# Mamba selective-scan layer followed by a SwiGLU layer, in chunks

A Trainium2 kernel in raw Bass, and a series of changes to it. Each change is traced through the code, then its result is given.

The kernel runs a Mamba block and a SwiGLU block over chunks of 512 tokens, and each chunk's step has 64 beats, one per pair of state index `n` and channel block `m`. In a beat the Activation engine makes the decay factors in `exp`, Pool makes the inputs in `times_b`, the Vector engine runs `scan` into `h`, and the PE transposes `h` for the weighted sum over states. Around the scan, the tables `FILL_AT`, `READ_AT` and `BEAT` place the projections of the next chunks and the output, normalisation and SwiGLU work of the two previous chunks. The integer MLP weights are cast once, in nine parts, during the first chunk. Each engine has its own program, and explicit semaphores with counts per chunk order every hand-over of a buffer or PSUM bank.

## The inputs

The reference program's inputs, by name, type and shape:

~~~text
L0_attn_x: float32 [4, 2048, 256]
L0_attn_W_in: float32 [256, 1024]
L0_attn_conv_w: float32 [512, 4]
L0_attn_conv_b: float32 [512]
L0_attn_W_x: float32 [512, 48]
L0_attn_W_dt: float32 [16, 512]
L0_attn_b_dt: float32 [512]
L0_attn_A_log: float32 [512, 16]
L0_attn_D: float32 [512]
L0_attn_W_out: float32 [512, 256]
L0_ffn_w_gate: int32 [768, 256]
L0_ffn_w_up: int32 [768, 256]
L0_ffn_w_down: int32 [256, 768]
~~~

## The kernel

This version passes the check below. Parts that the changes do not touch are left out, as marked.

~~~python
from contextlib import ExitStack
import numpy as np
import concourse.bass as bass
from concourse import mybir
F32 = mybir.dt.float32
F32R = mybir.dt.float32r
F16 = mybir.dt.float16
I32 = mybir.dt.int32
ALU = mybir.AluOpType
ACT = mybir.ActivationFunctionType
P = 128
T = 512
TT = T // P
KCONV = 4
HALO = KCONV - 1
LN_EPS = 1e-5
W_SCALE = 1.0 / 127.0
EXP_SET = "natural_log_exp_and_others"
SILU_SET = "silu_and_others"
FILL_AT = {"xin2": (2, 2), "xin3": (5, 7), "yt0": (6,), "yt1": (9,), "conv0": (10,), "o0": (10, 10, 13, 13),
           "o1": (13, 13, 14, 14), "conv1": (14,), "o2": (17, 17, 17, 18), "o3": (18, 18, 18, 18), "conv2": (19,),
           "res0": (20, 20), "res1": (23, 24), "x1t0": (26,), "conv3": (26,), "x1t1": (28,), "res2": (31, 31),
# ... lines 23 to 28 left out
FILLS = list(FILL_AT)
FRONT = ("xin", "conv", "res", "dtb", "ct", "dt")
BANK = {"xin2": 1, "xin3": 0, "yt0": 1, "yt1": 1, "conv0": 0, "o0": 1, "o1": 0, "conv1": 1, "o2": 1, "o3": 0,
# ... lines 32 to 35 left out
F_FILLS = sorted((name for name in FILLS if name.rstrip("0123456789") in FRONT), key=lambda name: FILL_AT[name][-1])
K_FILLS = sorted((name for name in FILLS if name not in F_FILLS), key=lambda name: FILL_AT[name][-1])
NK = len(K_FILLS)
K_AT = {name: n for n, name in enumerate(K_FILLS)}
FILL_BANKS = 2
EARLY_FILL = {"xin0": (0, 0), "xin1": (1, 3), "xin2": (5, 5), "xin3": (7, 7), "conv0": (4,), "conv1": (8,),
              "conv2": (14,), "conv3": (21,)}
EARLY_READ = {"xin0": 1, "xin1": 4, "xin2": 8, "xin3": 9, "conv0": 5.5, "conv1": 10, "conv2": 15, "conv3": 23}
UPPER = LOWER = 2
TURN_AT, WEIGH_AT, ADD_AT, BACK_AT = (4, 4, 6, 7), (5, 7), (5, 7), (7, 9)
GT = 4
READ_AT = {"xin0": -6.5, "conv0": 13.5, "res0": 25, "xin1": 2, "conv1": 16, "res1": 26, "xin2": 4.5, "conv2": 23,
           "res2": 32.5, "xin3": 9, "conv3": 28.5, "res3": 35, "dtb": 45, "ct": 47, "dt0": 48.5, "dt1": 50.5,
           "dt2": 52, "dt3": 54, "yt0": 8, "yt1": 10, "o0": 13.5, "o1": 14.5, "o2": 19, "o3": 19, "x1t0": 27.5,
           "x1t1": 29.5, "gate0": 36, "up0": 45.5, "gate1": 37, "up1": 45.5, "gate2": 38.5, "up2": 45.5,
           "gate3": 39.5, "up3": 48, "gate4": 40, "up4": 48, "gate5": 41, "up5": 50, "down0": 54, "down1": 59.5,
           "down2": 61.5, "down3": 63}
BEAT = {"soft exp": [48.5, 51, 56.5, 56.5], "soft ln": [49, 51.5, 57, 59.5], "add u": [52, 55, 60, 63],
        "times u": [53, 56, 63, 63], "x1 cut": [29, 35], "x1 low": [30.5, 31.5], "y upper": [5.5, 6.5],
        "times z": [8, 11, 13, 17], "mean": [21, 64], "rstd": [22, 79], "shift": [24, 90],
        "square": [(21, 21, 21, 21), (64, 65, 67, 76)], "norm": [(25, 26, 26, 26), (94, 100, 104, 104)],
        "halo": -23.5, "silu uz": [31, 32.5], "silu gate": [43.5, 45]}
FIRST_FILLS = ["xin0", "xin1", "xin2", "xin3", "conv2", "conv0", "conv1", "conv3", "dtb", "dt0", "dt1", "ct", "dt2", "dt3"]
FIRST_RES = ["o0", "o1", "o2", "o3"]
FIRST_CONVS = [2, 0, 1, 3]
DIAGONAL = FIRST_CONVS[0]
WARM = 20
CAST_AT = (12, 13, 14, 15, 18, 19, 36, 38, 40)
WEIGHT_PARTS = len(CAST_AT)
FIRST_AT = {name: n for n, name in enumerate(FIRST_FILLS)}
FIRST_BANKS = FILL_BANKS + 4
assert sorted(FIRST_FILLS + ["res0", "res1", "res2", "res3"]) == sorted(F_FILLS)
STORE_AT = max(int(BEAT["norm"][1][-1]) + 1 - 64, 0)
AHEAD = 2
DBU = 4
HOLD = (0, 3)
SILUS = sorted(int(BEAT[name][0]) for name in ("silu uz", "silu gate"))
# ... lines 73 to 77 left out
AFTER_SILU = [start + AHEAD + 1 for start in SILUS]
HELD = {start + 1 + HOLD[n]: start + AHEAD for n, start in enumerate(SILUS) if HOLD[n]}
assert all(last < product < 64 and product - last <= DBU for product, last in HELD.items())
SLOTS = (0, 0.5)
def due(names, beat):
    return [name for name in names if READ_AT[name] == beat]
def fill_at(c, name):
    return EARLY_FILL[name] if c == 1 and name in EARLY_FILL else FILL_AT[name]
def read_at(c, name):
    return EARLY_READ[name] if c == 1 and name in EARLY_READ else READ_AT[name]
def halo_at(c):
    return max(BEAT["halo"], 0) if c == 1 else BEAT["halo"]
def fronts(i, beat, chunks):
    return [(c, beat + 64 * (i + 1 - c)) for c in (i + 1, i + 2) if c < chunks]
def state_due(at, i, beat):
    n, off = divmod(beat - at, 4)
    if off:
        return None
    return (i, n) if n >= 0 else (i - 1, n + 16)
def in_steps(at, beat, first, last):
    return not (first if beat < at else last)
def rows_due(kind, which, beat):
    return [t for t, at in enumerate(BEAT[kind][which]) if at == beat]
def tiles_due(kind, beat):
    return [n for n, at in enumerate(BEAT[kind]) if at == beat]
def mamba_swiglu(nc, x, x_t, w_in, conv_w, conv_b, w_x, w_dt, b_dt, a_log, d_skip, w_out, w_gate_t, w_up_t,
                 w_down_t, out):
    rows, DM = x.shape
    DI = w_out.shape[0]
    NS = a_log.shape[1]
    R = w_dt.shape[0]
    HID = w_down_t.shape[0]
    SEQ = 2048
    NCH = rows // T
    PER_SEQ = SEQ // T
    KK, DB, HB = DM // P, DI // P, HID // P
    NH = NS * DB
    NUP, NLOW = NS * UPPER, NS * LOWER
    NSUM = (NS - 1) * LOWER
    HALF = UPPER * P
    DP = DB // 2
    PIECE = 2
    NB = NS // PIECE
    SLIDE = PER_SEQ * NS // 2 - 1
# ... lines 122 to 124 left out
    XB, XC = 32, 64
    XD = P
    GROUP = P // KCONV
    GROUPS = P // GROUP
# ... lines 129 to 131 left out
    b_rows = nc.dram_tensor("b_rows", [2, NS, T], F32, kind="Internal").ap()
    with ExitStack() as ctx:
        def sb(name, shape, dt=F32):
            return ctx.enter_context(nc.sbuf_tensor(name, shape, dt))
        def bank(name):
            return ctx.enter_context(nc.psum_tensor(name, [P, T], F32))
        def sem(name):
            return ctx.enter_context(nc.semaphore(name))
# ... lines 140 to 152 left out
        ident = sb("ident", [P, P])
        xt_s = sb("xt_s", [P, KK, T])
        xin = sb("xin", [P, DB, HALO + T + HALO])
        xs = sb("xs", [P, GROUPS, T])
        u = sb("u", [P, 2, DB, T])
        z = sb("z", [P, 2, DB, T])
        delta = sb("delta", [P, 2, DB, T])
        du = sb("du", [P, 2, DB, T])
        xd = sb("xd", [XD, T])
        ct = sb("ct", [P, 2, TT, NS])
        brep = sb("brep", [P, 2, PIECE, T])
        dbu = sb("dbu", [P, DBU, T])
        da_ahead = sb("da_ahead", [P, AHEAD, T])
        h = sb("h", [P, 2, DB, T + SLIDE])
        acc = sb("acc", [P, 2, LOWER, DI])
# ... lines 168 to 197 left out
        res_raw, conv_raw, u_ready, z_ready = sem("res_raw"), sem("conv_raw"), sem("u_ready"), sem("z_ready")
        first_res_ready, first_res_raw = sem("first_res_ready"), sem("first_res_raw")
        first_b_ready, rows_set = sem("first_b_ready"), sem("rows_set")
        xd_ready, ct_ready, dt_abs = sem("xd_ready"), sem("ct_ready"), sem("dt_abs")
        dt_exp, dt_ln = sem("dt_exp"), sem("dt_ln")
        relu_ready = sem("relu_ready")
        delta_ready, du_ready, b_written = sem("delta_ready"), sem("du_ready"), sem("b_written")
        b_loaded = [sem(f"b_loaded{n}") for n in range(2)]
        xr_loaded = [sem(f"xr_loaded{n}") for n in range(2)]
        kp_ready, diag_ready = sem("kp_ready"), sem("diag_ready")
        lower_done, res1_done = sem("lower_done"), sem("res1_done")
        upper_copied, lower_copied = sem("upper_copied"), sem("lower_copied")
        high_cut, high_ready, low_ready = sem("high_cut"), sem("high_ready"), sem("low_ready")
        gate_raw, gate_ready, hid_ready = sem("gate_raw"), sem("gate_ready"), sem("hid_ready")
        res2_done = sem("res2_done")
        mean_ready, sq_done = [[sem(f"{name}{n}") for n in range(2)] for name in ("mean_ready", "sq_done")]
        rstd_step, nmr_ready = [[sem(f"{name}{n}") for n in range(2)] for name in ("rstd_step", "nmr_ready")]
        tail_filled, y_tile = sem("tail_filled"), sem("y_tile")
        x1_ready = sem("x1_ready")
        o_ready, out_stored = sem("o_ready"), sem("out_stored")
        block = ctx.enter_context(nc.Block())
        def integers(n):
            flat = (kb[:, KK:KK + 3, :].rearrange("p n t -> p (n t)"), z[:, 1, :, :].rearrange("p m t -> p (m t)"))[n]
            return flat[:, 0:KK * HID].rearrange("p (k n) -> p k n", k=KK)
        def row_of_b(n):
            return acc[:, 0, n, 0:P]
        def high16(k):
            return kb[:, HB - KK + k, :].bitcast(F16)[:, 0:T]
        squares = kb[:, HB - 1, :].bitcast(mybir.dt.bfloat16).rearrange("p (t d) -> p t d", t=TT)
        def xt_place(c):
            return kb[:, 0:KK, :] if isinstance(c, int) and c == 1 else xt_s[:, :, :]
        def tap_rows(c, m, rows):
            if isinstance(c, int) and c == 0 and m:
                return h[rows, m // 2, :, 0:T]
            return xs[rows, :, :]
        def after(eng, semaphore, value):
            if not isinstance(value, int) or value > 0:
                eng.wait_ge(semaphore, value)
        def fill_bank(name):
            return fill_banks[BANK[name]]
        def front_bank(c, name):
            if isinstance(c, int) and c == 0:
                return (y_upper + fill_banks + [ht_upper, ht_lower])[FIRST_AT[name] % FIRST_BANKS]
            return fill_bank(name)
        def filled(c, name):
            kind = name.rstrip("0123456789")
            signal = {"xin": xin_filled, "conv": conv_filled, "res": res_filled}.get(kind, dt_filled)
            group = ("dtb", "ct", "dt") if signal is dt_filled else (kind,)
            order = [n for n in (FIRST_FILLS if c == 0 else F_FILLS) if n.rstrip("0123456789") in group]
            return signal, (c - (kind == "res")) * len(order) + order.index(name) + 1
        def ahead(beat):
            for start in SILUS:
                if start < beat <= start + AHEAD:
                    return beat - start - 1
            return None
        spare = da + fill_banks + [ht_upper, ht_lower] + y_upper
        DA0, DA1, FILL0, FILL1, HT0, HT1, TURN, YF = range(8)
        TAIL = {"y2": DA0, "y3": DA1, "o0": FILL1, "o1": HT0, "o2": HT1, "x0": YF, "o3": TURN,
                "g0 0": FILL1, "u0 0": HT0, "x1": DA0, "g0 1": HT1, "u0 1": TURN, "g0 2": DA1, "u0 2": FILL0,
                "g1 0": YF, "u1 0": DA0, "g1 1": FILL1, "u1 1": HT0, "g1 2": HT1, "u1 2": TURN,
                "d0": DA1, "d1": FILL0, "d2": YF, "d3": DA0}
        LAST, LPAR = NCH - 1, (NCH - 1) % 2
        HALFT = T // 2
        NPAIR = HB // 2
        def tail_bank(name):
            return spare[TAIL[name]]
        def wait_tail(eng, name):
            eng.wait_ge(tail_filled, list(TAIL).index(name) + 1)
        def tile(t):
            return slice(t * P, (t + 1) * P)
        def half_of(t):
            return slice(t * HALFT, (t + 1) * HALFT)
        def h_at(c, n):
            return SLIDE - (c % PER_SEQ * (NS // 2) + n // 2)
        def h_times(c, n, m, first, last):
            return h[:, n % 2, m, h_at(c, n) + first:h_at(c, n) + last]
        def h_end(c, n, m):
            return h_times(c, n, m, T - 1, T)
        def tail_high(t):
            return h[:, 0, t, HALFT:T].bitcast(F16).rearrange("p (k t) -> p k t", k=KK)
        def steps(step):
            for i in range(NCH):
                step(i, i % 2)
        @block.sync
        def _(sp):
            def load_xt(c):
                sp.dma_start(xt_place(c), xt_v[:, :, bass.ds(c * T, T)]).then_inc(xt_loaded, 16)
            def tokens(flat, start):
                return flat[bass.ds(start, T * DM)].rearrange("(t p d) -> p t d", p=P, t=TT)
            def load_x(c, par):
                sp.dma_start(xr[:, par, :, :], tokens(x_flat, c * (T * DM))).then_inc(xr_loaded[par], 16)
            def store(c, par):
                sp.wait_ge(o_ready, TT * (c + 1))
                sp.dma_start(tokens(out_flat, c * (T * DM)), xr[:, par, :, :]).then_inc(out_stored, 16)
# ... lines 292 to 299 left out
            def write_b(c):
                for half in range(2):
                    after(sp, b_loaded[half], 8 * NB * (c - 1))
                after(sp, xd_ready, 2 * c + 2)
                sp.dma_start(b_rows[c % 2, :, :], xd[XB:XB + NS, :]).then_inc(b_written, 16)
# ... lines 305 to 332 left out
            load_xt(1)
            sp.dma_start(wout_s[:, :, :], w_out.rearrange("(m p) n -> p m n", p=P)).then_inc(w_loaded, 16)
            for tile, w in ((integers(0), w_gate_t), (integers(1), w_up_t), (wd_s[:, :, :], w_down_t)):
                sp.dma_start(tile.bitcast(I32), w.rearrange("(k p) n -> p k n", p=P)).then_inc(w_loaded, 16)
            write_b(0)
            sp.wait_ge(b_written, 16)
# ... lines 339 to 386 left out
        def _(pe):
# ... lines 388 to 417 left out
            def wait_first(held):
                signal, count = taken(0, held)
                pe.wait_ge(signal, FIRST_CONVS.index(int(held[-1])) + 1 if held[:4] == "conv" else count)
# ... lines 421 to 467 left out
            def dt_proj(c, name, m):
                pe.wait_ge(xd_ready, 2 * c + 2)
                wait_bank(c, name)
                nc.tensor.matmul(front_bank(c, name)[:, :], wdt_s[:, m * P:(m + 1) * P], xd[:, :],
                                 start=True, stop=True).then_inc(dt_filled, 1)
            def turn_sum(c, name, par, pair):
                wait_bank(c, name)
                for k in range(2):
# ... lines 476 to 483 left out
            def turn_onto(dst, block, last):
                return nc.tensor.matmul(dst, lhsT=block, rhs=ident[:, :], is_transpose=True, start=False, stop=last,
                                        skip_group_check=True)
            def skip(bank, par, m, times, begins):
                nc.tensor.matmul(bank[:, m % 2 * HALF:(m % 2 + 1) * HALF], diag_d[:, m, :], u[:, par, m, times],
                                 start=begins, stop=False, skip_group_check=True)
            def out_proj(c, name, t, m):
                pe.wait_ge(upper_done if t < UPPER else lower_done, c * DP + m // 2 + 1)
                if m == 0:
                    wait_bank(c, name)
# ... lines 494 to 515 left out
            def down(c, name, t, n):
                if t == 0:
                    pe.wait_ge(hid_ready, c * HB + n + 1)
                if n == 0:
                    wait_bank(c, name)
# ... lines 521 to 524 left out
            def first_res(name, m, k):
# ... lines 526 to 529 left out
                if k == KK - 1:
                    mm.then_inc(first_res_ready, 1)
            def fill_front(c, name, part):
                kind, n, par = name.rstrip("0123456789"), int(name[-1]) if name[-1].isdigit() else 0, c % 2
                if kind == "xin":
# ... lines 535 to 543 left out
                else:
                    dt_proj(c, name, n)
            def fill_back(c, name, part):
                kind, n, par = name.rstrip("0123456789"), int(name[-1]), c % 2
                if kind == "yt":
                    turn_sum(c, name, par, n)
                elif kind == "o":
                    out_proj(c, name, n, part)
                elif kind == "x1t":
                    turn_x1(c, name, par, n)
                elif kind == "gate":
                    hidden(c, name, wg_s, n, part)
                elif kind == "up":
                    hidden(c, name, wu_s, n, part)
                else:
                    down(c, name, n, part)
# ... lines 560 to 568 left out
                                if at == now:
                                    fill_front(c, name, part)
                    elif i > 0:
                        for part, at in enumerate(FILL_AT[name]):
                            if at == beat:
                                fill_back(i - 1, name, part)
            def turn(bank, i, n, t):
                for m in range(DB):
                    mm = nc.tensor.transpose(bank[:, m * P:(m + 1) * P], h_times(i, n, m, t * P, (t + 1) * P), ident[:, :])
                return mm
            def turn_upper(i, n, k):
                pe.wait_ge(h_ready, i * NH + (n + 1) * DB)
                after(pe, gt_ready, i * NUP + n * UPPER + k)
                turn(ht_upper, i, n, k).then_inc(upper_turned, 1)
            def turn_lower(i, n, k):
                pe.wait_ge(h_ready, i * NH + (n + 1) * DB)
                before = n * LOWER + k - 1
                if 0 <= before < LOWER:
                    pe.wait_ge(acc_begun, i * LOWER + before + 1)
                else:
                    after(pe, acc_done, i * NSUM + max(before - LOWER + 1, 0))
                turn(ht_lower, i, n, UPPER + k).then_inc(lower_turned, 1)
            def turn_back(i, par, n, k):
                if n == 0 and k == 0:
                    after(pe, upper_copied, i * DP)
                pe.wait_ge(gt_ready, i * NUP + n * UPPER + k + 1)
                for m in range(DB):
                    mm = nc.tensor.matmul(y_upper[m // 2][:, (m % 2) * HALF + k * P:(m % 2) * HALF + (k + 1) * P],
                                          lhsT=gt[:, (n * UPPER + k) % GT, m * P:(m + 1) * P], rhs=ident[:, :],
                                          is_transpose=True, start=(n == 0 and k == 0 and m % 2 == 0),
                                          stop=(n == NS - 1 and k == UPPER - 1 and m % 2 == 1),
                                          skip_group_check=True)
                mm.then_inc(gt_back, 1)
                if k == 0 and 0 < n <= DB:
                    skip(y_upper[(n - 1) // 2], par, n - 1, slice(0, HALF), False)
# ... lines 604 to 615 left out
            def first_b(n):
                nc.tensor.matmul(da[n][:, :], row_of_b(n), xd[:, :],
                                 start=True, stop=True).then_inc(first_b_ready, 1)
# ... lines 619 to 645 left out
            pe.wait_ge(xd_ready, 2)
            pe.wait_ge(delta_ready, 1)
            pe.wait_ge(res_loaded, 16)
            def step(i, par):
                first, last = [isinstance(i, int) and i == c for c in (0, NCH - 1)]
                if isinstance(i, int) and i == 1:
                    pe.wait_ge(w_loaded, 16 * 4)
                    pe.wait_ge(w_ready, WEIGHT_PARTS)
                for beat in range(NH):
                    turns(i, par, beat, first, False)
                    fill(i, beat)
            steps(step)
            def tail_skip(name, k):
                for m in range(DB):
                    nc.tensor.matmul(tail_bank(name)[:, tile(m)], diag_d[:, m, :], u[:, LPAR, m, tile(UPPER + k)],
                                     start=(m == 0), stop=False, skip_group_check=True)
# ... lines 662 to 667 left out
            def tail_turn_y(name, k):
                pe.wait_ge(acc_done, NCH * NSUM - (LOWER - 1 - k))
                for m in range(DB):
                    mm = turn_onto(tail_bank(name)[:, tile(m)], acc[:, LPAR, k, tile(m)], m == DB - 1)
                mm.then_inc(tail_filled, 1)
# ... lines 673 to 678 left out
            def tail_turn_x1(name, half):
# ... lines 680 to 684 left out
                mm.then_inc(tail_filled, 1)
            def tail_hidden(name, w, half, pair):
                pe.wait_ge(high_ready, LAST * KK + half + 1)
                pe.wait_ge(low_ready, LAST * KK + half + 1)
# ... lines 689 to 695 left out
            def tail_down(name, t):
                pe.wait_ge(hid_ready, LAST * HB + NPAIR * (t // 2 + 1))
                for n in range(HB):
                    mm = nc.tensor.matmul(tail_bank(name)[:, 0:DM], kb[:, n, tile(t)], wd_s[:, n, :],
                                          start=(n == 0), stop=(n == HB - 1))
                mm.then_inc(tail_filled, 1)
            pe.wait_ge(h_ready, NCH * NH)
            pe.wait_ge(res2_done, NCH * TT)
            for name in TAIL:
# ... lines 705 to 716 left out
                elif kind == "d":
                    pe.wait_ge(gate_raw, LAST * HB + (3, 3, 4, 4)[n])
                    pe.wait_ge(hid_ready, LAST * HB + (3, 3, 4, 4)[n])
                    tail_down(name, n)
                elif n == 0:
                    pe.wait_ge(res1_done, LAST * TT + min(2 + pair * 2, TT))
                    tail_hidden(name, wg_s if kind == "g" else wu_s, n, pair)
                else:
                    if pair:
                        pe.wait_ge(gate_raw, LAST * HB + pair)
                        pe.wait_ge(hid_ready, LAST * HB + pair)
                    tail_hidden(name, wg_s if kind == "g" else wu_s, n, pair)
        @block.scalar
        def _(act):
            def copy(dst, src):
                return nc.scalar.activation(dst, src, ACT.Copy)
            def front(c, par, beat):
                if beat == halo_at(c):
                    start = T + (HALO if c % PER_SEQ == 0 else 0)
                    after(act, xin_ready, c * (DB + 1))
                    copy(xin[:, :, 0:HALO], xin[:, :, start:start + HALO]).then_inc(xin_ready, 1)
                read_front(c, par, [name for name in F_FILLS if read_at(c, name) == beat])
                for m in tiles_due("soft exp", beat):
# ... lines 740 to 742 left out
            def read_front(c, par, names):
                for name in names:
# ... lines 745 to 747 left out
                    if name[:3] == "xin":
                        act.wait_ge(xin_ready, c * (DB + 1) + 1)
                        copy(xin[:, m, HALO:HALO + T], b[:, :]).then_inc(xin_ready, 1)
                    elif name[:3] == "res":
                        if isinstance(c, int) and c == 1 and m == 0:
                            act.wait_ge(w_ready, 6)
                        after(act, lower_done, (c - 2) * DP + m // 2 + 1)
                        copy(z[:, par, m, :], b[:, :]).then_inc(res_raw, 1)
                    elif name[:4] == "conv":
                        if c > 1:
# ... lines 758 to 767 left out
                    else:
                        if c:
                            nc.scalar.activation(du[:, par, m, :], b[:, :], ACT.Relu).then_inc(relu_ready, 1)
                        nc.scalar.activation(delta[:, par, m, :], b[:, :], ACT.Abs).then_inc(dt_abs, 1)
                        if not c:
                            soft_exp(c, par, m)
                            soft_ln(c, par, m)
            def soft_exp(c, par, m):
                act.wait_ge(dt_abs, c * DB + m + 1)
                nc.scalar.activation(delta[:, par, m, :], delta[:, par, m, :], ACT.Exp, scale=-1.0).then_inc(dt_exp, 1)
            def soft_ln(c, par, m):
                act.wait_ge(dt_exp, c * DB + m + 1)
                nc.scalar.activation(delta[:, par, m, :], delta[:, par, m, :], ACT.Ln, bias=1.0).then_inc(dt_ln, 1)
            def silu_u(c, par):
                act.wait_ge(conv_raw, (c + 1) * DB)
                nc.scalar.activation(u[:, par, :, :], u[:, par, :, :], ACT.Silu).then_inc(u_ready, 1)
            def silu_z(c, par):
                act.wait_ge(res_raw, c * DB)
                nc.scalar.activation(z[:, par, :, :], z[:, par, :, :], ACT.Silu).then_inc(z_ready, 1)
            def silu_g(c, half):
                blocks = slice(half * HB // 2, (half + 1) * HB // 2)
                act.wait_ge(gate_raw, c * HB + (half + 1) * HB // 2)
                nc.scalar.activation(kb[:, blocks, :], kb[:, blocks, :], ACT.Silu).then_inc(gate_ready, 1)
            def minus_mean(c, which):
                act.wait_ge((res1_done, res2_done)[which], (c + which + 1) * TT)
                after(act, nmr_ready[which], c)
                nc.scalar.activation(neg_mean[:, which, :], row_sum[:, which, :], ACT.Copy, scale=-1.0 / DM)\
                    .then_inc(mean_ready[which], 1)
            def square(c, par, which, t):
                act.wait_ge(mean_ready[which], c + 1)
                nc.scalar.activation(squares[:, t, :], xr[:, par, t, :], ACT.Square, bias=neg_mean[:, which, t:t + 1],
                                     accum_out=sq[:, which, t:t + 1]).then_inc(sq_done[which], 1)
            def reciprocal_std(c, which):
                after(act, (x1_ready, o_ready)[which], TT * c)
                act.wait_ge(sq_done[which], TT * (c + 1))
                nc.scalar.activation(rstd[:, which, :], sq[:, which, :], ACT.Ln, bias=eps_s[:, 0:1], scale=1.0 / DM)\
                    .then_inc(rstd_step[which], 1)
                act.wait_ge(rstd_step[which], 2 * c + 1)
                nc.scalar.activation(rstd[:, which, :], rstd[:, which, :], ACT.Exp, scale=-0.5).then_inc(rstd_step[which], 1)
            def cast(n, k):
                if n == 0 and k == 0:
                    act.wait_ge(w_loaded, 16 * 4)
                if n < 2:
                    third = slice(k * (HID // 3), (k + 1) * (HID // 3))
                    copy((wg_s, wu_s)[n][:, :, third], integers(n)[:, :, third].bitcast(I32)).then_inc(w_ready, 1)
                else:
                    third = slice(2 * k, 2 * k + 2)
                    nc.scalar.activation(wd_s[:, third, :], wd_s[:, third, :].bitcast(I32), ACT.Copy, scale=W_SCALE)\
                        .then_inc(w_ready, 1)
            def copy_y(pair, times, y):
                return copy(kb[:, 2 * pair:2 * pair + 2, times], y.rearrange("p (m t) -> p m t", m=2))
            def back(c, par, beat):
                for pair in tiles_due("y upper", beat):
                    act.wait_ge(res2_done, TT * (c + 1))
                    act.wait_ge(gt_back, (c + 1) * NUP)
                    copy_y(pair, slice(0, HALF), y_upper[pair]).then_inc(upper_copied, 1)
                for name in due(K_FILLS, beat):
                    n = int(name[-1])
                    b = fill_bank(name)
                    if name[:2] == "yt":
                        act.wait_ge(kp_ready, c * NK + K_AT[name] + 1)
                        copy_y(n, slice(HALF, T), b).then_inc(lower_copied, 1)
                    elif name[:3] == "x1t":
                        act.wait_ge(kp_ready, c * NK + K_AT[name] + 1)
                        copy(high16(n), b[:, :]).then_inc(high_cut, 1)
                    elif name[:4] == "gate":
                        act.wait_ge(kp_ready, c * NK + K_AT[name] + 1)
                        nc.scalar.activation(kb[:, n, :], b[:, :], ACT.Copy, scale=W_SCALE)\
                            .then_inc(gate_raw, 1)
                for k in tiles_due("x1 cut", beat):
                    act.wait_ge(high_cut, c * KK + k + 1)
                    copy(x1t[:, 0, k, :], high16(k)).then_inc(high_ready, 1)
                norms(c, par, beat)
            def tail_std(which, t):
# ... lines 842 to 846 left out
                nc.scalar.activation(rstd[:, which, t:t + 1], sq[:, which, t:t + 1], ACT.Ln, bias=eps_s[:, 0:1],
                                     scale=1.0 / DM).then_inc(rstd_step[which], 1)
                act.wait_ge(rstd_step[which], 2 * (LAST + t) + 1)
                nc.scalar.activation(rstd[:, which, t:t + 1], rstd[:, which, t:t + 1], ACT.Exp, scale=-0.5)\
                    .then_inc(rstd_step[which], 1)
            def tail_cut(half):
                wait_tail(act, f"x{half}")
                copy(tail_high(half), tail_bank(f"x{half}").rearrange("p (k t) -> p k t", k=KK)).then_inc(high_cut, 1)
                act.wait_ge(high_cut, LAST * KK + half + 1)
                copy(x1t[:, 0, :, half_of(half)], tail_high(half)).then_inc(high_ready, 1)
            def tail_gate(half, pair):
                name = f"g{half} {pair}"
                wait_tail(act, name)
# ... lines 860 to 866 left out
                    for t in rows_due("square", which, beat):
                        square(c, par, which, t)
                for which in tiles_due("rstd", beat):
                    reciprocal_std(c, which)
            def exp(i, par, beat):
                n, m = beat // DB, beat % DB
                if n == 0:
                    act.wait_ge(delta_ready, i * DB + m + 1)
                slot = ahead(beat)
                if slot is None:
                    dst, used = da[beat % 2], beat - 2
                    while ahead(used) is not None:
                        used -= 2
                else:
                    dst = da_ahead[:, slot, :]
                    window = SILUS.index(beat - slot - 1)
                    used = (SILUS[window - 1] - (0 if window else NH)) + 1 + slot
                after(act, h_ready, i * NH + used + 1)
                nc.scalar.activation(dst[:, :], delta[:, par, m, :], ACT.Exp, scale=a_s[:, m, n:n + 1])\
                    .then_inc(da_ready, 1)
            def weigh(i, par, n, k):
                if n == 0:
                    act.wait_ge(ct_ready, i + 1)
                act.wait_ge(upper_turned, i * NUP + n * UPPER + k + 1)
                after(act, gt_back, i * NUP + n * UPPER + k + 1 - GT)
                nc.scalar.activation(gt[:, (n * UPPER + k) % GT, :], ht_upper[:, :], ACT.Copy, scale=ct[:, par, k, n:n + 1])\
                    .then_inc(gt_ready, 1)
            def begin_sum(i, par, k):
                act.wait_ge(ct_ready, i + 1)
                act.wait_ge(lower_turned, i * NLOW + k + 1)
                nc.scalar.activation(acc[:, par, k, :], ht_lower[:, :], ACT.Copy, scale=ct[:, par, UPPER + k, 0:1])\
                    .then_inc(acc_begun, 1)
# ... lines 899 to 912 left out
            act.wait_ge(tiles_set, 4)
            copy(xin[:, :, 0:HALO], xin[:, :, T:T + HALO]).then_inc(xin_ready, 1)
            read_front(0, 0, ["xin0"])
            for m in FIRST_CONVS[1:]:
                act.wait_ge(xin_ready, m + 2)
                for k in range(1, KCONV, 2):
                    act.dma_start(tap_rows(0, m, slice(k, P, KCONV)), xin[:, m, k:k + T]).then_inc(first_loaded[m], 16)
            for m in FIRST_CONVS:
                act.wait_ge(*filled(0, f"conv{m}"))
# ... lines 922 to 933 left out
            def between(i, par, at):
                first, last = i == 0, i == NCH - 1
                if i >= 2:
                    norms(i - 2, par, NH + at)
                if not first:
                    back(i - 1, 1 - par, at)
                if first:
                    for part in [n for n, cast_at in enumerate(CAST_AT) if cast_at == at]:
                        cast(*divmod(part, 3))
                    for m, name in enumerate(FIRST_RES):
                        if READ_AT[name] == at:
                            act.wait_ge(first_res_ready, m + 1)
                            copy(z[:, 0, m, :], fill_bank(name)[:, :]).then_inc(first_res_raw, 1)
                for c, now in fronts(i, at, NCH):
                    front(c, c % 2, now)
# ... lines 949 to 997 left out
        def _(pool):
            nc.gpsimd.memset(ident[:, :], 0.0).then_inc(ident_zero, 1)
            pool.wait_ge(ident_zero, 1)
            nc.gpsimd.affine_select(out=ident[:, :], in_=ident[:, :], compare_op=ALU.not_equal, fill=1.0, base=0,
                                    pattern=[[-1, P]], channel_multiplier=1).then_inc(ident_ready, 1)
            pool.wait_ge(ident_ready, 1)
            pool.wait_ge(small_loaded, 16 * 7)
            for m in range(DB):
                nc.gpsimd.tensor_scalar(diag_d[:, m, :], ident[:, :], d_s[:, m:m + 1], None, ALU.mult).then_inc(diag_ready, 1)
            def times_b(i, par, beat):
                n, m = beat // DB, beat % DB
                if n == 0:
                    pool.wait_ge(du_ready, i * DB + m + 1)
                if n % PIECE == 0 and m == 0:
                    piece = n // PIECE
                    pool.wait_ge(b_loaded[piece % 2], 8 * NB * i + 16 * (piece // 2 + 1))
                used = beat - DBU if beat >= DBU else max(b for b in range(NH) if b % DBU == beat) - NH
                after(pool, h_ready, i * NH + max(used, HELD.get(beat, used)) + 1)
                nc.gpsimd.tensor_tensor(dbu[:, beat % DBU, :], du[:, par, m, :],
                                        brep[:, n // PIECE % 2, n % PIECE, :], ALU.mult).then_inc(dbu_ready, 1)
            def shift(c, which):
                pool.wait_ge(mean_ready[which], c + 1)
                pool.wait_ge(rstd_step[which], 2 * (c + 1))
                nc.gpsimd.tensor_tensor(nmr[:, which, :], neg_mean[:, which, :], rstd[:, which, :], ALU.mult)\
                    .then_inc(nmr_ready[which], 1)
            def normalise(c, par, which, t):
                pool.wait_ge(nmr_ready[which], c + 1)
                nc.gpsimd.tensor_scalar(xr[:, par, t, :], xr[:, par, t, :], rstd[:, which, t:t + 1],
                                        nmr[:, which, t:t + 1], ALU.mult, ALU.add)\
                    .then_inc((x1_ready, o_ready)[which], 1)
            def positive_part(c, par, m):
                pool.wait_ge(relu_ready, (c - 1) * DB + m + 1)
                pool.wait_ge(dt_ln, c * DB + m + 1)
                nc.gpsimd.tensor_tensor(delta[:, par, m, :], delta[:, par, m, :], du[:, par, m, :], ALU.add)\
                    .then_inc(delta_ready, 1)
            def times_u(c, par, m):
                pool.wait_ge(u_ready, c)
                pool.wait_ge(delta_ready, c * DB + m + 1)
                nc.gpsimd.tensor_tensor(du[:, par, m, :], delta[:, par, m, :], u[:, par, m, :], ALU.mult)\
                    .then_inc(du_ready, 1)
            def times_z(c, par, k):
                if k < DP:
                    pool.wait_ge(z_ready, c + 1)
                    pool.wait_ge(upper_copied, c * DP + k + 1)
                else:
                    pool.wait_ge(lower_copied, c * DP + k - DP + 1)
                blocks, times = slice(k % DP * 2, k % DP * 2 + 2), slice(0, HALF) if k < DP else slice(HALF, T)
                nc.gpsimd.tensor_tensor(kb[:, blocks, times], kb[:, blocks, times], z[:, par, blocks, times], ALU.mult)\
                    .then_inc(upper_done if k < DP else lower_done, 1)
            def step(i, par):
                first, last = [isinstance(i, int) and i == c for c in (0, NCH - 1)]
                for beat in range(NH):
                    times_b(i, par, beat)
                    for which in [] if first else tiles_due("shift", beat):
                        shift(i - 1, which)
                    for which in [] if isinstance(i, int) and i < 2 else tiles_due("shift", NH + beat):
                        shift(i - 2, which)
                    for which in range(2):
                        for t in [] if first else rows_due("norm", which, beat):
                            normalise(i - 1, 1 - par, which, t)
# ... lines 1058 to 1073 left out
        def _(dve):
# ... lines 1075 to 1081 left out
            def back(c, par, beat):
                for name in due(K_FILLS, beat):
                    n, m = K_AT[name], int(name[-1])
                    if name[:2] == "up":
                        dve.wait_ge(gate_ready, 2 * c + m // (HB // 2) + 1)
                        dve.wait_ge(kp_ready, c * NK + n + 1)
                        nc.vector.scalar_tensor_tensor(out=kb[:, m, :], in0=fill_bank(name)[:, :], scalar=W_SCALE,
                                                       in1=kb[:, m, :], op0=ALU.mult, op1=ALU.mult)\
                            .then_inc(hid_ready, 1)
                    elif name[0] == "o":
                        if m == 0:
                            dve.wait_ge(xr_loaded[par], 8 * (c - par) + 16)
                        residual(c, par, name, 0)
                    elif name[:4] == "down":
                        residual(c, par, name, 1)
                for k in tiles_due("x1 low", beat):
                    dve.wait_ge(high_cut, c * KK + k + 1)
                    nc.vector.tensor_tensor(x1t[:, 1, k, :], fill_bank(f"x1t{k}")[:, :], high16(k), ALU.subtract)\
                        .then_inc(low_ready, 1)
# ... lines 1101 to 1136 left out
            def tail_low(half):
                dve.wait_ge(high_cut, LAST * KK + half + 1)
                nc.vector.tensor_tensor(x1t[:, 1, :, half_of(half)],
                                        tail_bank(f"x{half}").rearrange("p (k t) -> p k t", k=KK), tail_high(half),
                                        ALU.subtract).then_inc(low_ready, 1)
            def tail_hid(half, pair):
                name = f"u{half} {pair}"
                hid = kb[:, 2 * pair:2 * pair + 2, half_of(half)]
                dve.wait_ge(gate_raw, LAST * HB + half * NPAIR + pair + 1)
                wait_tail(dve, name)
                nc.vector.scalar_tensor_tensor(out=hid, in0=tail_bank(name).rearrange("p (n t) -> p n t", n=2),
                                               scalar=W_SCALE, in1=hid, op0=ALU.mult, op1=ALU.mult)\
                    .then_inc(hid_ready, 1)
            def scan(i, beat):
# ... lines 1151 to 1158 left out
                nc.vector.tensor_tensor_scan(h_times(i, n, m, 0, T), da[beat % 2][:, :] if slot is None
                                             else da_ahead[:, slot, :], dbu[:, beat % DBU, :],
                                             0.0 if begins else h_end(i - 1, n, m),
                                             ALU.mult, ALU.add).then_inc(h_ready, 1)
            def sum_states(i, par, n, k):
                if n == 0:
                    return
                dve.wait_ge(lower_turned, i * NLOW + n * LOWER + k + 1)
                if n == 1:
                    dve.wait_ge(acc_begun, i * LOWER + k + 1)
# ... lines 1169 to 1203 left out
            def first_xin(m):
                name = f"xin{m}"
                dve.wait_ge(*filled(0, name))
                dve.wait_ge(xin_ready, m + 1)
                nc.vector.tensor_copy(xin[:, m, HALO:HALO + T], front_bank(0, name)[:, :]).then_inc(xin_ready, 1)
# ... lines 1209 to 1274 left out
def groups_apart(w):
    xin, res = w[:, :w.shape[1] // 2], w[:, w.shape[1] // 2:]
    xin = xin.reshape(w.shape[0], -1, KCONV, P // KCONV).swapaxes(2, 3).reshape(xin.shape)
    return np.concatenate([xin, res], axis=1)
def taps_first(w):
    group = P // KCONV
    return w.reshape(-1, group, KCONV).transpose(1, 2, 0).reshape(P, -1)
def kernel(L0_attn_x, L0_attn_W_in, L0_attn_conv_w, L0_attn_conv_b, L0_attn_W_x, L0_attn_W_dt, L0_attn_b_dt,
# ... lines 1283 to 1300 left out
    args = [nc.dram_tensor(name, a.shape, mb.dt.from_np(a.dtype), kind="ExternalInput").ap()
            for name, a in arrays.items()]
    out = nc.dram_tensor("out", rows.shape, mb.dt.from_np(rows.dtype), kind="ExternalOutput").ap()
# ... lines 1304 to 1307 left out
~~~

## The check

Each version is built for the chip and then run in the instruction-level simulator with its race detector on. The run must end, and the outputs must be finite and agree with the reference within bounds. A version can fail by a data race (a PSUM bank conflict among them), a semaphore race, a deadlock, NaN or inf, wrong values, a read of memory that it has not written, or a refusal by the build. The simulator fills memory that was never written with NaN and refuses most reads of bytes that still belong to an earlier tile.

## Change 1, to the kernel above

~~~diff
--- before.py
+++ after.py
@@ -60,8 +60,7 @@
 FIRST_CONVS = [2, 0, 1, 3]
 DIAGONAL = FIRST_CONVS[0]
 WARM = 20
-CAST_AT = (12, 13, 14, 15, 18, 19, 36, 38, 40)
-WEIGHT_PARTS = len(CAST_AT)
+CAST_AT, WEIGHT_PARTS = 13, 9
 FIRST_AT = {name: n for n, name in enumerate(FIRST_FILLS)}
 FIRST_BANKS = FILL_BANKS + 4
 assert sorted(FIRST_FILLS + ["res0", "res1", "res2", "res3"]) == sorted(F_FILLS)
@@ -804,16 +803,6 @@
                     .then_inc(rstd_step[which], 1)
                 act.wait_ge(rstd_step[which], 2 * c + 1)
                 nc.scalar.activation(rstd[:, which, :], rstd[:, which, :], ACT.Exp, scale=-0.5).then_inc(rstd_step[which], 1)
-            def cast(n, k):
-                if n == 0 and k == 0:
-                    act.wait_ge(w_loaded, 16 * 4)
-                if n < 2:
-                    third = slice(k * (HID // 3), (k + 1) * (HID // 3))
-                    copy((wg_s, wu_s)[n][:, :, third], integers(n)[:, :, third].bitcast(I32)).then_inc(w_ready, 1)
-                else:
-                    third = slice(2 * k, 2 * k + 2)
-                    nc.scalar.activation(wd_s[:, third, :], wd_s[:, third, :].bitcast(I32), ACT.Copy, scale=W_SCALE)\
-                        .then_inc(w_ready, 1)
             def copy_y(pair, times, y):
                 return copy(kb[:, 2 * pair:2 * pair + 2, times], y.rearrange("p (m t) -> p m t", m=2))
             def back(c, par, beat):
@@ -938,8 +927,6 @@
                 if not first:
                     back(i - 1, 1 - par, at)
                 if first:
-                    for part in [n for n, cast_at in enumerate(CAST_AT) if cast_at == at]:
-                        cast(*divmod(part, 3))
                     for m, name in enumerate(FIRST_RES):
                         if READ_AT[name] == at:
                             act.wait_ge(first_res_ready, m + 1)
@@ -1015,6 +1002,17 @@
                 after(pool, h_ready, i * NH + max(used, HELD.get(beat, used)) + 1)
                 nc.gpsimd.tensor_tensor(dbu[:, beat % DBU, :], du[:, par, m, :],
                                         brep[:, n // PIECE % 2, n % PIECE, :], ALU.mult).then_inc(dbu_ready, 1)
+            def cast(n, k):
+                if n == 0 and k == 0:
+                    pool.wait_ge(w_loaded, 16 * 4)
+                if n < 2:
+                    third = slice(k * (HID // 3), (k + 1) * (HID // 3))
+                    nc.gpsimd.tensor_copy((wg_s, wu_s)[n][:, :, third], integers(n)[:, :, third].bitcast(I32))\
+                        .then_inc(w_ready, 1)
+                else:
+                    third = slice(2 * k, 2 * k + 2)
+                    nc.gpsimd.tensor_scalar(wd_s[:, third, :], wd_s[:, third, :].bitcast(I32), W_SCALE, None, ALU.mult)\
+                        .then_inc(w_ready, 1)
             def shift(c, which):
                 pool.wait_ge(mean_ready[which], c + 1)
                 pool.wait_ge(rstd_step[which], 2 * (c + 1))
@@ -1048,6 +1046,8 @@
                 first, last = [isinstance(i, int) and i == c for c in (0, NCH - 1)]
                 for beat in range(NH):
                     times_b(i, par, beat)
+                    if first and CAST_AT <= beat < CAST_AT + 2 * WEIGHT_PARTS and (beat - CAST_AT) % 2 == 0:
+                        cast(*divmod((beat - CAST_AT) // 2, 3))
                     for which in [] if first else tiles_due("shift", beat):
                         shift(i - 1, which)
                     for which in [] if isinstance(i, int) and i < 2 else tiles_due("shift", NH + beat):
~~~

The nine weight casts move from the Activation engine to Pool, one on every second beat of the first chunk from beat 13. Two things are to be checked: whether the parts reading `integers(1)` finish before the Activation engine writes chunk 1's `res` into `z`, and whether Pool reaches its sixth cast without needing anything the Activation engine issues after its wait for `w_ready` at 6.

Part p runs at beat 13 + 2p, so parts 3, 4 and 5, which read `integers(1)`, run at beats 19, 21 and 23. That view is the first 1536 values of `z[:, 1, :, :]`, blocks 0 to 2. Chunk 1's first write there is `res0`, behind `act.wait_ge(w_ready, 6)`, and blocks 1 to 3 follow on the same engine. The Trainium skill's GPSIMD page says that an instruction completes when all eight cores are done, and each core takes instructions in order. A count of 6 thus means that parts 0 to 5 have finished reading.

The Activation engine meets that wait in beat 25 of step 0. Pool's sixth cast stands behind `times_b` of beat 23, which asks for `h_ready` of 20. Those are the scans of beats 0 to 19, fed by `exp` calls of beats before 25. `shift` and `normalise` are skipped when `first`. `cast(0, 0)` waits for `w_loaded` at 64, which four loads of 16 supply. No circle exists, and part 8 at beat 29 brings the PE's nine.

Verdict: it passes the check.

Result: the version passed the check.

## Change 2, on top of change 1

~~~diff
--- before.py
+++ after.py
@@ -50,8 +50,8 @@
            "x1t1": 29.5, "gate0": 36, "up0": 45.5, "gate1": 37, "up1": 45.5, "gate2": 38.5, "up2": 45.5,
            "gate3": 39.5, "up3": 48, "gate4": 40, "up4": 48, "gate5": 41, "up5": 50, "down0": 54, "down1": 59.5,
            "down2": 61.5, "down3": 63}
-BEAT = {"soft exp": [48.5, 51, 56.5, 56.5], "soft ln": [49, 51.5, 57, 59.5], "add u": [52, 55, 60, 63],
-        "times u": [53, 56, 63, 63], "x1 cut": [29, 35], "x1 low": [30.5, 31.5], "y upper": [5.5, 6.5],
+BEAT = {"soft exp": [48.5, 51, 55.5, 56], "soft ln": [49, 51.5, 57, 58.5], "add u": [52, 55, 58, 60],
+        "times u": [55, 58, 62, 63], "x1 cut": [29, 35], "x1 low": [30.5, 31.5], "y upper": [5.5, 6.5],
         "times z": [8, 11, 13, 17], "mean": [21, 64], "rstd": [22, 79], "shift": [24, 90],
         "square": [(21, 21, 21, 21), (64, 65, 67, 76)], "norm": [(25, 26, 26, 26), (94, 100, 104, 104)],
         "halo": -23.5, "silu uz": [31, 32.5], "silu gate": [43.5, 45]}
@@ -200,6 +200,7 @@
         xd_ready, ct_ready, dt_abs = sem("xd_ready"), sem("ct_ready"), sem("dt_abs")
         dt_exp, dt_ln = sem("dt_exp"), sem("dt_ln")
         relu_ready = sem("relu_ready")
+        delta_added = [sem(f"delta_added{m}") for m in range(DB)]
         delta_ready, du_ready, b_written = sem("delta_ready"), sem("du_ready"), sem("b_written")
         b_loaded = [sem(f"b_loaded{n}") for n in range(2)]
         xr_loaded = [sem(f"xr_loaded{n}") for n in range(2)]
@@ -803,6 +804,16 @@
                     .then_inc(rstd_step[which], 1)
                 act.wait_ge(rstd_step[which], 2 * c + 1)
                 nc.scalar.activation(rstd[:, which, :], rstd[:, which, :], ACT.Exp, scale=-0.5).then_inc(rstd_step[which], 1)
+            def cast(n, k):
+                if n == 0 and k == 0:
+                    act.wait_ge(w_loaded, 16 * 4)
+                if n < 2:
+                    third = slice(k * (HID // 3), (k + 1) * (HID // 3))
+                    copy((wg_s, wu_s)[n][:, :, third], integers(n)[:, :, third].bitcast(I32)).then_inc(w_ready, 1)
+                else:
+                    third = slice(2 * k, 2 * k + 2)
+                    nc.scalar.activation(wd_s[:, third, :], wd_s[:, third, :].bitcast(I32), ACT.Copy, scale=W_SCALE)\
+                        .then_inc(w_ready, 1)
             def copy_y(pair, times, y):
                 return copy(kb[:, 2 * pair:2 * pair + 2, times], y.rearrange("p (m t) -> p m t", m=2))
             def back(c, par, beat):
@@ -859,8 +870,10 @@
                     reciprocal_std(c, which)
             def exp(i, par, beat):
                 n, m = beat // DB, beat % DB
-                if n == 0:
-                    act.wait_ge(delta_ready, i * DB + m + 1)
+                if n == 0 and i:
+                    act.wait_ge(delta_added[m], 16 * i)
+                elif n == 0:
+                    act.wait_ge(delta_ready, m + 1)
                 slot = ahead(beat)
                 if slot is None:
                     dst, used = da[beat % 2], beat - 2
@@ -1026,11 +1039,10 @@
             def positive_part(c, par, m):
                 pool.wait_ge(relu_ready, (c - 1) * DB + m + 1)
                 pool.wait_ge(dt_ln, c * DB + m + 1)
-                nc.gpsimd.tensor_tensor(delta[:, par, m, :], delta[:, par, m, :], du[:, par, m, :], ALU.add)\
-                    .then_inc(delta_ready, 1)
+                pool.dma_start(delta[:, par, m, :], du[:, par, m, :], accum_op=ALU.add).then_inc(delta_added[m], 16)
             def times_u(c, par, m):
                 pool.wait_ge(u_ready, c)
-                pool.wait_ge(delta_ready, c * DB + m + 1)
+                pool.wait_ge(delta_added[m], 16 * c)
                 nc.gpsimd.tensor_tensor(du[:, par, m, :], delta[:, par, m, :], u[:, par, m, :], ALU.mult)\
                     .then_inc(du_ready, 1)
             def times_z(c, par, k):
~~~

The sum of `du` into `delta` becomes an accumulating DMA with one `delta_added` semaphore per block, several beats move, and an Activation-side `cast` is defined again. Two things are to be checked: whether `exp` and `times_u` touch `delta` and `du` only after that chunk's DMA has fully landed, and whether every remaining wait on `delta_ready` is met by the first chunk's increments alone.

`positive_part` waits for `relu_ready` and `dt_ln` of its block, then issues the DMA with `.then_inc(delta_added[m], 16)`. It serves chunks from 1 on, so chunk c brings block m to 16·c. `exp` waits for `16 * i` at `n == 0`, the first use of each block, and `times_u` waits for `16 * c` before it reads `delta` and overwrites `du`. The Trainium skill's DMA page says that only the full count means that all data has landed. Chunk c + 1's DMA stands behind `times_u` of chunk c in Pool's program, so one DMA at a time uses a semaphore. The beats 52, 55, 58, 60 put each issue ahead of its product at 55, 58, 62, 63.

The printed waits left on `delta_ready` are `m + 1` in `exp`, at most 4, and 1 on the PE. In the version it starts from, `exp` of chunk 1 asked for 4 + m + 1 while `positive_part` added one per block from chunk 1 on, so chunk 0 supplies 4 by itself. Pool still makes the nine casts; the Activation engine's `cast` has no call in `between`.

Verdict: it passes the check.

Result: the version passed the check.

## Change 3, on top of change 1

~~~diff
--- before.py
+++ after.py
@@ -571,14 +571,14 @@
                         for part, at in enumerate(FILL_AT[name]):
                             if at == beat:
                                 fill_back(i - 1, name, part)
-            def turn(bank, i, n, t):
+            def turn(bank, n, t):
                 for m in range(DB):
-                    mm = nc.tensor.transpose(bank[:, m * P:(m + 1) * P], h_times(i, n, m, t * P, (t + 1) * P), ident[:, :])
+                    mm = nc.tensor.transpose(bank[:, m * P:(m + 1) * P], h[:, n % 2, m, t * P:(t + 1) * P], ident[:, :])
                 return mm
             def turn_upper(i, n, k):
                 pe.wait_ge(h_ready, i * NH + (n + 1) * DB)
                 after(pe, gt_ready, i * NUP + n * UPPER + k)
-                turn(ht_upper, i, n, k).then_inc(upper_turned, 1)
+                turn(ht_upper, n, k).then_inc(upper_turned, 1)
             def turn_lower(i, n, k):
                 pe.wait_ge(h_ready, i * NH + (n + 1) * DB)
                 before = n * LOWER + k - 1
@@ -586,7 +586,7 @@
                     pe.wait_ge(acc_begun, i * LOWER + before + 1)
                 else:
                     after(pe, acc_done, i * NSUM + max(before - LOWER + 1, 0))
-                turn(ht_lower, i, n, UPPER + k).then_inc(lower_turned, 1)
+                turn(ht_lower, n, UPPER + k).then_inc(lower_turned, 1)
             def turn_back(i, par, n, k):
                 if n == 0 and k == 0:
                     after(pe, upper_copied, i * DP)
~~~

The helper `turn` drops its chunk argument and reads `h` at columns `t * P` to `(t + 1) * P` instead of through `h_times`. Two things are to be checked: whether those columns hold the time steps that `scan` wrote through `h_times` for every chunk and `n`, and whether every column that the transposes read has been written and is ordered by the wait on `h_ready`.

`scan` writes `h_times(i, n, m, 0, T)`, which begins at column `h_at(i, n)`, that is 31 − (i % 4 · 8 + n // 2). With `PER_SEQ` of 4 and 16 states this is 31 for chunk 0 at n = 0, 27 at n = 8, and 7 down to 0 in a sequence's fourth chunk. `turn` now reads from column `t * P`, so its column q holds time step q − `h_at(i, n)`. The two agree only at n = 14 and 15 of every fourth chunk.

For chunk 0 and n = 0, columns 0 to 30 are outside what that scan writes, and steps 481 to 511 are never read by the transposes. `tap_rows` lays chunk 0's convolution taps into `h[rows, m // 2, :, 0:T]`, so the low columns hold foreign values. The wait `i * NH + (n + 1) * DB` on `h_ready` does order the transposes behind the four scans, but it cannot move columns.

`weigh` and `begin_sum` then multiply each transposed row by `ct` of its own token, while the row carries the state of a token up to 31 earlier. The sums over n mix differently shifted states, and the output is wrong.

Verdict: it gives wrong values.

Result: the version gave wrong values.

~~~text
output 0 (4, 2048, 256): relative error 6.683e-01 (under 2e-2 is asked for); farthest at (3, 1894, 126): -2.46966290473938 for 3.296503782272339
~~~

## Change 4, to the kernel above

~~~diff
--- before.py
+++ after.py
@@ -156,8 +156,13 @@
         xs = sb("xs", [P, GROUPS, T])
         u = sb("u", [P, 2, DB, T])
         z = sb("z", [P, 2, DB, T])
+        hid_parts = []
+        at = nc.sbuf_base
         delta = sb("delta", [P, 2, DB, T])
+        hid_parts.append(nc.alloc_sbuf_tensor_at("hid_high_part", [P, HB, T], F32R, offset=at))
+        at = nc.sbuf_base
         du = sb("du", [P, 2, DB, T])
+        hid_parts.append(nc.alloc_sbuf_tensor_at("hid_low_part", [P, HB, T], F32R, offset=at))
         xd = sb("xd", [XD, T])
         ct = sb("ct", [P, 2, TT, NS])
         brep = sb("brep", [P, 2, PIECE, T])
@@ -213,6 +218,9 @@
         mean_ready, sq_done = [[sem(f"{name}{n}") for n in range(2)] for name in ("mean_ready", "sq_done")]
         rstd_step, nmr_ready = [[sem(f"{name}{n}") for n in range(2)] for name in ("rstd_step", "nmr_ready")]
         tail_filled, y_tile = sem("tail_filled"), sem("y_tile")
+        skip_ready, hid_cut = sem("skip_ready"), sem("hid_cut")
+        hid_low, hid_low_last = sem("hid_low"), sem("hid_low_last")
+        hid_high, y_skipped = sem("hid_high"), sem("y_skipped")
         x1_ready = sem("x1_ready")
         o_ready, out_stored = sem("o_ready"), sem("out_stored")
         block = ctx.enter_context(nc.Block())
@@ -253,7 +261,7 @@
         spare = da + fill_banks + [ht_upper, ht_lower] + y_upper
         DA0, DA1, FILL0, FILL1, HT0, HT1, TURN, YF = range(8)
         TAIL = {"y2": DA0, "y3": DA1, "o0": FILL1, "o1": HT0, "o2": HT1, "x0": YF, "o3": TURN,
-                "g0 0": FILL1, "u0 0": HT0, "x1": DA0, "g0 1": HT1, "u0 1": TURN, "g0 2": DA1, "u0 2": FILL0,
+                "g0 0": FILL1, "u0 0": HT0, "g0 1": HT1, "u0 1": TURN, "x1": DA0, "g0 2": DA1, "u0 2": FILL0,
                 "g1 0": YF, "u1 0": DA0, "g1 1": FILL1, "u1 1": HT0, "g1 2": HT1, "u1 2": TURN,
                 "d0": DA1, "d1": FILL0, "d2": YF, "d3": DA0}
         LAST, LPAR = NCH - 1, (NCH - 1) % 2
~~~

Two tensors are placed at the addresses of `delta` and `du`, six semaphores are declared, and `x1` moves behind `u0 1` in `TAIL`. Two things are to be checked: whether the new `TAIL` order keeps every bank reuse and `tail_filled` count consistent with the order in which the other engines consume tiles, and whether `hid_high_part` and `hid_low_part` leave the layout and contents of other buffers intact.

The PE fills the tail tiles in the order of `TAIL`, and `wait_tail` takes its count from the same dictionary, so `x1` becomes tile 12 and `g0 1` and `u0 1` become 10 and 11. Matmuls complete in program order, as the Trainium skill's TensorE page says, so a count still means that the named tile is filled. Per bank nothing changes places: `DA0` serves y2, x1, u1 0, d3; `HT1` serves o2, g0 1, g1 2; `TURN` serves o3, u0 1, u1 2.

The two tiles now ahead of `x1` wait for `res1_done` at LAST·4 + 4, which covers the residuals that read o2 and o3. Their `high_ready` and `low_ready` waits are for half 0, already passed by `g0 0`. `x1` turns the second half of the tokens, whose values come from those same residuals, so no wait becomes circular. After `x1` the set of filled tiles is the former one.

Each new tensor is 6 · 512 · 4 = 12288 bytes per partition, inside the 16384 of `delta` or `du`. The diff adds no instruction that reads or writes them, and none that uses the new semaphores.

Verdict: it passes the check.

Result: the version passed the check.

## Change 5, on top of change 1

~~~diff
--- before.py
+++ after.py
@@ -50,8 +50,8 @@
            "x1t1": 29.5, "gate0": 36, "up0": 45.5, "gate1": 37, "up1": 45.5, "gate2": 38.5, "up2": 45.5,
            "gate3": 39.5, "up3": 48, "gate4": 40, "up4": 48, "gate5": 41, "up5": 50, "down0": 54, "down1": 59.5,
            "down2": 61.5, "down3": 63}
-BEAT = {"soft exp": [48.5, 51, 56.5, 56.5], "soft ln": [49, 51.5, 57, 59.5], "add u": [52, 55, 60, 63],
-        "times u": [53, 56, 63, 63], "x1 cut": [29, 35], "x1 low": [30.5, 31.5], "y upper": [5.5, 6.5],
+BEAT = {"soft exp": [48.5, 51, 55.5, 56], "soft ln": [49, 51.5, 57, 58.5], "add u": [52, 55, 58, 60],
+        "times u": [55, 58, 62, 63], "x1 cut": [29, 35], "x1 low": [30.5, 31.5], "y upper": [5.5, 6.5],
         "times z": [8, 11, 13, 17], "mean": [21, 64], "rstd": [22, 79], "shift": [24, 90],
         "square": [(21, 21, 21, 21), (64, 65, 67, 76)], "norm": [(25, 26, 26, 26), (94, 100, 104, 104)],
         "halo": -23.5, "silu uz": [31, 32.5], "silu gate": [43.5, 45]}
@@ -200,6 +200,7 @@
         xd_ready, ct_ready, dt_abs = sem("xd_ready"), sem("ct_ready"), sem("dt_abs")
         dt_exp, dt_ln = sem("dt_exp"), sem("dt_ln")
         relu_ready = sem("relu_ready")
+        delta_added = [sem(f"delta_added{n}") for n in range(2)]
         delta_ready, du_ready, b_written = sem("delta_ready"), sem("du_ready"), sem("b_written")
         b_loaded = [sem(f"b_loaded{n}") for n in range(2)]
         xr_loaded = [sem(f"xr_loaded{n}") for n in range(2)]
@@ -859,8 +860,10 @@
                     reciprocal_std(c, which)
             def exp(i, par, beat):
                 n, m = beat // DB, beat % DB
-                if n == 0:
-                    act.wait_ge(delta_ready, i * DB + m + 1)
+                if n == 0 and i:
+                    act.wait_ge(delta_added[m // 2], 16 * i)
+                elif n == 0:
+                    act.wait_ge(delta_ready, m + 1)
                 slot = ahead(beat)
                 if slot is None:
                     dst, used = da[beat % 2], beat - 2
@@ -1026,11 +1029,13 @@
             def positive_part(c, par, m):
                 pool.wait_ge(relu_ready, (c - 1) * DB + m + 1)
                 pool.wait_ge(dt_ln, c * DB + m + 1)
-                nc.gpsimd.tensor_tensor(delta[:, par, m, :], delta[:, par, m, :], du[:, par, m, :], ALU.add)\
-                    .then_inc(delta_ready, 1)
+                if m % 2:
+                    pair = slice(m - 1, m + 1)
+                    pool.dma_start(delta[:, par, pair, :], du[:, par, pair, :], accum_op=ALU.add)\
+                        .then_inc(delta_added[m // 2], 16)
             def times_u(c, par, m):
                 pool.wait_ge(u_ready, c)
-                pool.wait_ge(delta_ready, c * DB + m + 1)
+                pool.wait_ge(delta_added[m // 2], 16 * c)
                 nc.gpsimd.tensor_tensor(du[:, par, m, :], delta[:, par, m, :], u[:, par, m, :], ALU.mult)\
                     .then_inc(du_ready, 1)
             def times_z(c, par, k):
~~~

The sum of `du` into `delta` becomes one accumulating DMA per pair of blocks, issued at the odd block with one `delta_added` semaphore per pair, and several beats move. Two things are to be checked: whether Pool issues each pair's DMA before any `times_u` that waits for it, beat 55 included, and whether the odd block's waits on `relu_ready` and `dt_ln` cover both blocks.

`positive_part` issues the DMA when `m % 2` is 1, so pair 0 goes out at beat 55 and pair 1 at beat 60. `times_u` runs at 55 and 58 for pair 0 and at 62 and 63 for pair 1. Only beat 55 holds both an issue and a wait on it. `tiles_due` lists a beat's blocks for one kind at a time. The kernel above has `add u` and `times u` of block 3 both at beat 63, where `times_u` needs the `delta_ready` increment of that very addition on the same queue, and it passes. Additions thus precede products within a beat, and pair 0's DMA is issued before `times_u` of block 0 waits.

For m = 1 the waits are `relu_ready` at (c − 1)·4 + 2 and `dt_ln` at c·4 + 2. The Activation engine is a strict FIFO and handles the blocks in order, with reads at 48.5 and 50.5 and `soft_ln` at 49 and 51.5, so the second count includes block 0. For m = 3 the counts end in 4. `exp` and `times_u` await the pair's full 16 per chunk before touching `delta` or `du`, and the next chunk's DMA follows those products.

Verdict: it passes the check.

Result: the version passed the check.

## Change 6, to the kernel above

This one passes the check and is taken as given; later changes start from it.

~~~diff
--- before.py
+++ after.py
@@ -1015,6 +1015,17 @@
                 after(pool, h_ready, i * NH + max(used, HELD.get(beat, used)) + 1)
                 nc.gpsimd.tensor_tensor(dbu[:, beat % DBU, :], du[:, par, m, :],
                                         brep[:, n // PIECE % 2, n % PIECE, :], ALU.mult).then_inc(dbu_ready, 1)
+            def cast(n, k):
+                if n == 0 and k == 0:
+                    pool.wait_ge(w_loaded, 16 * 4)
+                if n < 2:
+                    third = slice(k * (HID // 3), (k + 1) * (HID // 3))
+                    nc.gpsimd.tensor_copy((wg_s, wu_s)[n][:, :, third], integers(n)[:, :, third].bitcast(I32))\
+                        .then_inc(w_ready, 1)
+                else:
+                    third = slice(2 * k, 2 * k + 2)
+                    nc.gpsimd.tensor_scalar(wd_s[:, third, :], wd_s[:, third, :].bitcast(I32), W_SCALE, None, ALU.mult)\
+                        .then_inc(w_ready, 1)
             def shift(c, which):
                 pool.wait_ge(mean_ready[which], c + 1)
                 pool.wait_ge(rstd_step[which], 2 * (c + 1))
~~~

## Change 7, on top of change 6

~~~diff
--- before.py
+++ after.py
@@ -60,8 +60,7 @@
 FIRST_CONVS = [2, 0, 1, 3]
 DIAGONAL = FIRST_CONVS[0]
 WARM = 20
-CAST_AT = (12, 13, 14, 15, 18, 19, 36, 38, 40)
-WEIGHT_PARTS = len(CAST_AT)
+CAST_AT, WEIGHT_PARTS = 13, 9
 FIRST_AT = {name: n for n, name in enumerate(FIRST_FILLS)}
 FIRST_BANKS = FILL_BANKS + 4
 assert sorted(FIRST_FILLS + ["res0", "res1", "res2", "res3"]) == sorted(F_FILLS)
@@ -938,8 +937,6 @@
                 if not first:
                     back(i - 1, 1 - par, at)
                 if first:
-                    for part in [n for n, cast_at in enumerate(CAST_AT) if cast_at == at]:
-                        cast(*divmod(part, 3))
                     for m, name in enumerate(FIRST_RES):
                         if READ_AT[name] == at:
                             act.wait_ge(first_res_ready, m + 1)
@@ -1059,6 +1056,8 @@
                 first, last = [isinstance(i, int) and i == c for c in (0, NCH - 1)]
                 for beat in range(NH):
                     times_b(i, par, beat)
+                    if first and CAST_AT <= beat < CAST_AT + 2 * WEIGHT_PARTS and (beat - CAST_AT) % 2 == 0:
+                        cast(*divmod((beat - CAST_AT) // 2, 3))
                     for which in [] if first else tiles_due("shift", beat):
                         shift(i - 1, which)
                     for which in [] if isinstance(i, int) and i < 2 else tiles_due("shift", NH + beat):
~~~

The Activation engine's calls of `cast` are removed, `CAST_AT` becomes a single beat, and Pool's `step` calls its own `cast` on every second beat of the first chunk. Two things are to be checked: whether the casts from `integers(1)` finish before chunk 1's `res` overwrites `z`, and whether Pool's nine calls raise `w_ready` to each awaited count without a circular wait with the Activation engine.

`(beat - CAST_AT) // 2` runs from 0 to 8 over beats 13, 15, ..., 29, and `divmod` by 3 gives each part once. Parts 3 to 5, at beats 19, 21 and 23, read `integers(1)`, which lies in `z[:, 1, 0:3, :]`. Chunk 1's `res0` copy into that half of `z` waits for `w_ready` at 6, and the other blocks come later on the Activation engine. Each Pool core takes instructions in order and an instruction completes when all cores are done, so 6 covers part 5.

The name `cast` in Pool's `step` is Pool's own function, and `w_ready` rises by one per call to 9, which the PE awaits on entering chunk 1. The Activation engine halts for 6 in beat 25 of step 0. Before part 5 Pool must pass `times_b` of beat 23, which asks `h_ready` for 20, that is `exp` of beats 0 to 19, all issued earlier. Part 8 follows `times_b` of beat 29, which asks for 26; by then the Activation engine's wait is met and its `exp` calls go on. `w_loaded` at 64 comes from four loads on the SP queue, so no engine waits in a circle.

Verdict: it passes the check.

Result: the version passed the check.
